# A change to a kernel

A Trainium2 kernel in raw Bass. Each change is traced through the code before it is run; then its result is given, and at the end why.

## The inputs

From the reference program:

~~~python
kernel_name = 'mk_macaron_d2_jaxref_r8_5182d2'
~~~

The reference program's inputs, by name, type and shape:

~~~text
L0_attn_hidden_states: float32 [2, 1024, 256]
L0_attn_Wq: float32 [256, 256]
L0_attn_Wk: float32 [256, 256]
L0_attn_Wv: float32 [256, 256]
L0_attn_Wo: float32 [256, 256]
L0_ffn_proj1: float32 [1024, 256]
L0_ffn_proj1_bias: float32 [1024]
L0_ffn_proj2: float32 [256, 1024]
L0_ffn_proj2_bias: float32 [256]
L0_ffn_gate_w: float32 [256, 8]
L1_attn_Wq: float32 [2048, 256]
L1_attn_Wk: float32 [512, 256]
L1_attn_Wv: float32 [512, 256]
L1_attn_Wo: float32 [256, 2048]
L1_attn_bo: float32 [256]
L1_ffn_W1: float32 [6, 1024, 256]
L1_ffn_B1: float32 [6, 1024]
L1_ffn_W2: float32 [6, 256, 1024]
L1_ffn_B2: float32 [6, 256]
L1_ffn_LN_G: float32 [5, 256]
L1_ffn_LN_B: float32 [5, 256]
~~~

## The kernel

This version passes the check below. Parts that the changes do not touch are left out, as marked.

~~~python
from contextlib import ExitStack
import concourse.bass as bass
import numpy as np
from concourse import mybir
from concourse.alu_op_type import AluOpType as ALU
PART = 128
BATCH, SEQ, DIM = 2, 1024, 256
TOKENS = BATCH * SEQ
HIDDEN = 1024
BLOCKS = 6
CHUNK = 512
CHUNKS = TOKENS // CHUNK
TILES = TOKENS // PART
TPC = CHUNK // PART
KD = DIM // PART
# ... lines 16 to 21 left out
GROUP = 4
GROUPS = BATCH * HEADS // GROUP
QT = SEQ // PART
# ... lines 25 to 42 left out
SECOND_ROT = 6 * KD * HIDDEN - (V_ROWS + QT * DIM + 2 * CHUNK)
# ... lines 44 to 47 left out
def build(nc, a):
# ... lines 49 to 52 left out
    with ctx:
        def sb(name, shape, dt=f32, stack=ctx):
            return stack.enter_context(nc.sbuf_tensor(name, shape, dt))
        def sem(name):
            return ctx.enter_context(nc.semaphore(name))
# ... lines 58 to 62 left out
        xTf = sb("xTf", [PART, KD, CHUNK])
# ... lines 64 to 75 left out
        negmax = sb("negmax", [PART, 2, QT])
        rowsum = sb("rowsum", [PART, 2, QT])
        rowinv = sb("rowinv", [PART, 2, QT])
# ... lines 79 to 92 left out
        v_sb = sb("v_sb", [PART, 2, QT, HD1], f32r, att)
# ... lines 94 to 103 left out
        nmT = sb("nmT", [GROUP * QT, 2, 2, PART], f32r, att)
# ... lines 105 to 109 left out
        ctx_n = sb("ctx_n", [PART, QT, DIM], f32, att)
# ... lines 111 to 125 left out
        ps = ctx.enter_context(nc.psum_tensor("ps", [PART, 8, CHUNK], f32))
        HPS, YPS, TPS = 0, 4, 6
        y_ps = ps[:, YPS:YPS + 2, :].rearrange("p b (t e) -> p (b t) e", e=DIM)
# ... lines 129 to 180 left out
        exp_done = sem("exp_done")
# ... lines 182 to 189 left out
        misc_high = sem("misc_high")
        misc_free = sem("misc_free")
# ... lines 192 to 214 left out
        def walk(p, engine, step):
            def at(blk, c, par, kind):
                return p.g0 + CHUNKS * blk + c, p.s0 + CHUNKS * blk + c, c, blk, par, kind
            def block_steps(blk, par, kind, before):
# ... lines 219 to 221 left out
                elif p.k == 2:
# ... lines 223 to 246 left out
        def wait(e, semaphore, v):
            if positive(v):
                e.wait_ge(semaphore, v)
        def wait_apart(e, *waits):
# ... lines 251 to 254 left out
            for semaphore, v in waits:
                wait(e, semaphore, v)
        def pe_transpose_chunk(pe, s):
            pe.wait_ge(xn_ready, s + 1)
            wait(pe, aff_done, s)
            for k in range(KD):
                for t in range(TPC):
                    last = nc.tensor.transpose(ps[:, TPS + k, t * PART:(t + 1) * PART],
                                               xn[:, t, k * PART:(k + 1) * PART], ident[:])
            last.then_inc(tr_ready, 1)
        def pe_step(pe, p, at, prev):
# ... lines 266 to 272 left out
            def mm1(j):
                wait(pe, gelu_done, HT * g + j + 1 - 4)
                first = True
                for wp, xp in PARTS:
                    for k in range(KD):
                        last = nc.tensor.matmul(
                            ps[:, HPS + j % 4, :],
                            w[par][:, wp, 0, k * HIDDEN + j * PART:k * HIDDEN + (j + 1) * PART],
                            xT[:, xp, k, bass.ds(c * CHUNK, CHUNK)], start=first,
                            stop=(wp, xp) == (0, 0) and k == KD - 1)
                        first = False
                last.then_inc(hid_ready, 1)
            for j in range(HT):
# ... lines 286 to 290 left out
                elif prev is not None:
# ... lines 292 to 298 left out
        def pe_second(pe, at, j):
            g, s, c, blk, par, kind = at
            pe.wait_ge(low_done, HT * g + j + 1)
            for t in range(TPC):
                if j == 0 and t % 2 == 0:
                    wait(pe, y_free, 2 * g - 1 + t // 2)
                for n, (hp, wp) in enumerate(PARTS):
                    last = nc.tensor.matmul(
                        y_ps[:, t, :], hid[:, hp, j % 4, t * PART:(t + 1) * PART],
                        w[par][:, wp, 1, j * DIM:(j + 1) * DIM],
                        start=j == 0 and n == 0 and t % 2 == 0, stop=j == HT - 1 and n == 2,
                        skip_group_check=True)
# ... lines 311 to 320 left out
        def act_affine(act, s, c, row):
            wait_apart(act, (tr_ready, s + 1),
                       (xT_ready, s))
            for k in range(KD):
                last = nc.scalar.activation(xTf[:, k, :], ps[:, TPS + k, :], ACT.Identity,
# ... lines 326 to 329 left out
            nc.scalar.activation(xT[:, 0, :, bass.ds(c * CHUNK, CHUNK)], xTf[:], ACT.Copy)\
                .then_inc(xTh_done, 1)
        def act_step(act, p, at, prev):
            g, s, c, blk, par, kind = at
            def gelu(j):
                wait_apart(act, (hid_ready, HT * g + j + 1),
                           (low_done, HT * g + j + 1 - 4))
                nc.scalar.activation(gel[:, j % 4, :], ps[:, HPS + j % 4, :], ACT.Gelu,
                                     bias=b1[:, bass.ds((p.tab + blk) * HT + j, 1)]).then_inc(gelu_done, 1)
            def high(j):
                act.wait_ge(gelu_done, HT * g + j + 1)
                wait(act, mm2_done, HT * g + j + 1 - 4)
                nc.scalar.activation(hid[:, 0, j % 4, :], gel[:, j % 4, :], ACT.Copy).then_inc(round_done, 1)
# ... lines 343 to 375 left out
        def dve_norm(dve, s, c, inner, xb_made, before, chunks=1, early=False):
# ... lines 377 to 386 left out
            def src(t):
                return rb[:, t, :] if inner else x[:, bass.ds(c * TPC + t, 1), :]
            def statistics():
                for t in range(tiles):
                    last = nc.vector.bn_stats(stats[:, t, :], src(t))
# ... lines 392 to 407 left out
            def apply(chunk):
                assert n[0] == NORM_LINKS
                if not early:
                    wait(dve, tr_ready, s + chunk)
                elif chunk:
                    dve.wait_ge(misc_ready, uses(GROUPS - 1, "n", chunk, 2 * chunk - 1) + 1)
                if not isinstance(xb_made, int) or xb_made > 0:
                    wait(dve, xb_ready, xb_made + chunk)
                for t in range(TPC):
                    at = chunk * TPC + t
                    last = nc.vector.tensor_scalar(xn[:, t, :], src(at), mv[:, at, 0:1], rstd[:, at:at + 1],
                                                   ALU.subtract, ALU.mult)
                last.then_inc(xn_early if early else xn_ready, 1)
            return [statistics, variance, newton, newton, newton] + [lambda k=k: apply(k) for k in range(chunks)]
        def dve_low_input(dve, s, c):
            dve.wait_ge(xTh_done, s + 1)
            chunk = bass.ds(c * CHUNK, CHUNK)
            nc.vector.tensor_tensor(xT[:, 1, :, chunk], xTf[:], xT[:, 0, :, chunk].bitcast(f32),
                                    ALU.subtract).then_inc(xT_ready, 1)
        def dve_step(dve, p, at, prev):
            g, s, c, blk, par, kind = at
            def low(j):
                dve.wait_ge(round_done, HT * g + j + 1)
                nc.vector.tensor_tensor(hid[:, 1, j % 4, :], gel[:, j % 4, :],
                                        hid[:, 0, j % 4, :].bitcast(f32), ALU.subtract).then_inc(low_done, 1)
# ... lines 433 to 510 left out
        def entry_high(act, p, quarters=range(4)):
            act.wait_ge(w_loaded, 16 * (p.n0 + 1))
            for q in quarters:
                nc.scalar.activation(quarter(w[p.n0 % 2][:, 0], q), quarter(entry_raw(p), q), ACT.Copy)\
                    .then_inc(w_high, 1)
        def entry_low(e, engine, p, quarters):
            for q in quarters:
                e.wait_ge(w_high, 4 * p.n0 + q + 1)
                engine.tensor_tensor(quarter(w[p.n0 % 2][:, 1], q), quarter(entry_raw(p), q),
                                     quarter(w[p.n0 % 2][:, 0], q).bitcast(f32), ALU.subtract).then_inc(w_split, 1)
# ... lines 521 to 524 left out
        def act_split(act, p, at):
# ... lines 526 to 528 left out
            nc.scalar.activation(w_flat[1 - par][0][:, cols], wraw_flat[:, cols], ACT.Copy).then_inc(w_high, 1)
        def dve_split(dve, p, at):
# ... lines 531 to 533 left out
            nc.vector.tensor_tensor(w_flat[1 - par][1][:, cols], wraw_flat[:, cols],
                                    w_flat[1 - par][0][:, cols].bitcast(f32), ALU.subtract).then_inc(w_split, 1)
        def pool_post(pool, p, at):
# ... lines 537 to 539 left out
            elif p.l1 and kind == "inner":
# ... lines 541 to 554 left out
        S_PS, AV_PS, MISC_PS = 0, 6, 7
# ... lines 556 to 588 left out
        def which_group(i1):
            return 1 if not isinstance(i1, int) or 0 < i1 < GROUPS - 1 else 2 * (i1 > 0)
# ... lines 591 to 593 left out
        def uses(i1, item, h, n):
            group = i1 + h // GROUP
            return A1_MISC * group + USES[which_group(group)][item, h % GROUP, n]
        def score_banks(qt):
            return (S_PS + qt, 1) if qt < 4 else (S_PS + 2 * (qt % 2), 2)
        def score_view(qt):
            bank, n = score_banks(qt)
            return ps[:, bank:bank + n, :].rearrange("p b n -> p (b n)")[:, 0:(qt + 1) * PART]
        def p_rows(qt):
            whole, at = (p_lo, P_AT(qt)) if qt < 4 else (p_hi, P_AT(qt) - P_AT(4))
            return whole[:, at:at + (qt + 1) * PART]
        BANK_USED = {0: -1, 1: -1, 2: 0, 3: 0, 4: 2, 5: 4, 6: 5, 7: 6}
        def key_tile(m):
            qc, kt = (0, m) if m < 4 else (1, m - 4)
            return qc, kt, max(0, kt - 4 * qc)
        def attention(e, engine, items):
            def run(i1, *span):
                group = [items(e, i1 + over) for over in (-1, 0, 1)]
                ahead = opening_items(e, engine) if isinstance(i1, int) and i1 == 0 else {}
                for item, head, n in in_order(engine, *span):
                    for part in ahead.pop((item, head, n), ()):
                        part()
                    group[head // GROUP + 1][item](head % GROUP, n)
                assert not ahead
            run(0, range(-1, GROUP), 0, 2 * GROUP)
            with e.Fori(1, GROUPS - 1) as i1:
                run(i1, range(GROUP), -1, 2 * GROUP)
            group = [items(e, GROUPS - 1 + over) for over in (-1, 0)]
            closing = closing_items(e, engine)
            for item, head, n in in_order(engine, range(GROUP + 1), -1, GROUP, 0):
                for at in [at for at in closing if at == (item, head, n)]:
                    closing.pop(at)()
                group[head // GROUP + 1][item](head % GROUP, n)
            assert not closing
        def opening_items(e, engine):
            p, at = phase(2), tail(phase(2))
            g, s, c = at[:3]
            if engine == "pe":
                def turned():
                    e.wait_ge(misc_free, uses(0, "w", 0, 1) + 1)
                    pe_transpose_chunk(e, s)
                return {("k", 0, 0): [lambda: pe_second(e, at, HT - 3), lambda: e.wait_ge(aff_done, s)],
                        ("k", 0, 1): [lambda: pe_second(e, at, HT - 2)],
                        ("v", 0, 0): [lambda: pe_second(e, at, HT - 1)],
                        ("t", 0, 0): [lambda: e.wait_ge(y_free, 2 * g + 2)],
                        ("s", 0, 6): [turned],
                        ("m", 0, 0): [lambda: e.wait_ge(aff_done, s + 1)]}
            if engine == "act":
                return {("exp", 0, 6): [lambda: act_affine(e, s, c, 0)]}
            norm = dve_norm(e, s, c, False, xb_before(p, at), s - p.s0 + p.norms0)
            return {("v", 0, 0): [lambda: dve_take(e, p, at)], ("v", 0, 1): norm[:1], ("q", 0, 1): norm[1:2],
                    ("max", 0, 0): norm[2:3], ("max", 0, 1): norm[3:4], ("max", 0, 2): norm[4:5],
                    ("max", 0, 3): norm[5:], ("max", 0, 7): [lambda: dve_low_input(e, s, c)]}
        def closing_items(e, engine):
            p = phase(3)
            if engine == "act":
                return {("high", 3, 10): lambda: entry_high(e, p, (0, 1))}
            if engine == "dve":
                norm = dve_early_norm(e, p)
                def begin():
                    e.wait_ge(misc_free, A1_MISC * (GROUPS - 2))
                    norm[0]()
# ... lines 656 to 661 stand in the diff
            at = {"k": 0, "v": 1, "q": 2 + h, "o": 6 + h}[which] * DIM
            if which == "o":
                return w_o1[:, part, h * DIM:(h + 1) * DIM]
            return w_kvq[:, part, at + k * HD1:at + (k + 1) * HD1]
        A1_PIECE = {"k": 0, "v": 1, "q": 2, "o": 6}
        def pe_att(pe, i1):
            i, b, g = group_of(i1)
            def scores(h, qt):
                u, width = GROUP * i + h, (qt + 1) * PART
                wait(pe, exp_done, QT * u + BANK_USED[qt])
                if qt == 0:
                    pe.wait_ge(misc_free, uses(i1, "q", h, 1) + 1)
                base = score_banks(qt)[0]
                for bank in range((width + CHUNK - 1) // CHUNK):
                    n = min(CHUNK, width - bank * CHUNK)
                    dst = ps[:, base + bank, 0:n]
                    q, k = slice(qt * PART, (qt + 1) * PART), slice(bank * CHUNK, bank * CHUNK + n)
                    diagonal = bank == qt // 4
                    for x3, (qp, kp) in enumerate(PARTS):
                        last = nc.tensor.matmul(dst, q_sb[:, h % 2, qp, q], k_sb[:, kp, k],
                                                start=x3 == 0, stop=x3 == 2 and not diagonal)
                    if diagonal:
                        last = nc.tensor.matmul(ps[:, base + bank, n - PART:n], ident_b[:], mask_b[:],
                                                start=False, stop=True)
                last.then_inc(s_ready, 1)
            def transpose(h, m):
                u, (qc, kt, q0) = GROUP * i + h, key_tile(m)
                if kt == 0:
                    pe.wait_ge(exp_done, QT * u + 4 * qc + 4)
                wait(pe, pt_low, 12 * u + m - 1)
                for qi in range(q0, TPC):
                    last = nc.tensor.transpose(ps[:, T_BANKS[m % 2], qi * PART:(qi + 1) * PART],
                                               p_rows(4 * qc + qi)[:, kt * PART:(kt + 1) * PART], ident[:])
                last.then_inc(pt_ready, 1)
            def product(h, m):
                u, (qc, kt, q0) = GROUP * i + h, key_tile(m)
                if h == 0 and m in (0, 8):
                    pe.wait_ge(misc_free, uses(i1, "w", 0, m // 8) + 1)
                pe.wait_ge(pt_low, 12 * u + m + 1)
                if kt == 0:
                    wait(pe, ctx_low, 2 * u + qc)
                cols = slice(q0 * PART, CHUNK)
                for n, (vp, pp) in enumerate(PARTS):
                    last = nc.tensor.matmul(ps[:, AV_PS, cols], v_sb[:, vp, kt, :], pT[:, pp, m % PT_SLOTS, cols],
                                            start=kt == 0 and n == 0, stop=kt == 3 + 4 * qc and n == 2)
                last.then_inc(av_done, 1)
# ... lines 708 to 718 stand in the diff
                last.then_inc(misc_ready, 1)
            def transpose_early(h, n):
                c, k = n // KD, n % KD
                pe.wait_ge(xn_early, c + 1)
                wait(pe, misc_free, uses(i1, "n", h, n))
                for t in range(TPC):
                    last = nc.tensor.transpose(ps[:, MISC_PS, t * PART:(t + 1) * PART],
                                               xn[:, t, k * PART:(k + 1) * PART], ident[:])
                last.then_inc(misc_ready, 1)
            def transpose_values(h, r):
                wait(pe, misc_free, uses(i1, "w", h, r))
                for t in range(TPC):
                    last = nc.tensor.transpose(ps[:, MISC_PS, t * PART:(t + 1) * PART],
                                               xTf[:, r, t * PART:(t + 1) * PART], ident[:])
                last.then_inc(misc_ready, 1)
            def out_tiles(t0, weight, done):
                for t in range(2):
                    for n, (cp, wp) in enumerate(PARTS):
                        last = nc.tensor.matmul(ps[:, MISC_PS, t * DIM:(t + 1) * DIM],
                                                ctxT[:, cp, (t0 + t) * PART:(t0 + t + 1) * PART], weight(wp),
                                                start=t == 0 and n == 0, stop=n == 2, skip_group_check=True)
                last.then_inc(done, 1)
            def head_output(h, r):
                pe.wait_ge(ctx_low, 2 * (GROUP * i + h) + r // 2 + 1)
                pe.wait_ge(misc_free, uses(i1, "wo", h, r))
                pe.wait_ge(w1_split, 10 * i1 + 6 + h + 1)
                out_tiles(2 * r, lambda wp: a1_piece(wp, "o", h), misc_ready)
            return dict(s=scores, t=transpose, m=product, wo=head_output, w=transpose_values, n=transpose_early,
                        q=lambda h, half: project("q", h, half), k=lambda h, half: project("k", h, half),
                        v=lambda h, half: project("v", h, half))
        def act_att(act, i1):
            i, b, g = group_of(i1)
            def exp(h, qt):
                u = GROUP * i + h
                act.wait_ge(max_ready, QT * u + qt + 1)
                wait(act, pt_ready, 12 * (u - 1) + (12 if qt >= 4 else 4))
                nc.scalar.activation(p_rows(qt), score_view(qt), ACT.Exp,
                                     bias=negmax[:, h % 2, qt:qt + 1],
                                     accum_out=rowsum[:, h % 2, qt:qt + 1]).then_inc(exp_done, 1)
            def high(h, m):
                u, q0 = GROUP * i + h, key_tile(m)[2]
                act.wait_ge(pt_ready, 12 * u + m + 1)
                wait(act, av_done, 12 * u + m + 1 - PT_SLOTS)
                nc.scalar.activation(pT[:, 0, m % PT_SLOTS, q0 * PART:],
                                     ps[:, T_BANKS[m % 2], q0 * PART:],
                                     ACT.Copy).then_inc(pt_high, 1)
            def ctx_part(h, qc):
                u, cols = GROUP * i + h, slice(qc * CHUNK, (qc + 1) * CHUNK)
                act.wait_ge(av_done, 12 * u + 4 + 8 * qc)
                wait(act, misc_ready, uses(i1, "wo", h - 1, 2 * qc + 1) + 1)
                nc.scalar.activation(ctxT[:, 0, cols], ps[:, AV_PS, :], ACT.Copy).then_inc(ctx_high, 1)
            def projected(which, h, half):
                act.wait_ge(misc_ready, uses(i1, which, h, half) + 1)
                if which == "w":
                    wait(act, av_done, 12 * GROUP * i - 4 * (1 - half))
                    dst = v_sb[:, 0, 4 * half:4 * half + 4, :].rearrange("p t n -> p (t n)")
# ... lines 775 to 781 stand in the diff
                nc.scalar.activation(xT[:, 0, k, c * CHUNK:(c + 1) * CHUNK], ps[:, MISC_PS, :], ACT.Copy)\
                    .then_inc(misc_high, 1)
            return dict(exp=exp, high=high, c=ctx_part, n=early,
                        q=lambda h, half: projected("q", h, half), k=lambda h, half: projected("k", h, half),
                        w=lambda h, half: projected("w", h, half))
        def dve_att(dve, i1):
            i, b, g = group_of(i1)
            def maximum(h, qt):
                dve.wait_ge(s_ready, QT * (GROUP * i + h) + qt + 1)
                nc.vector.tensor_reduce(negmax[:, h % 2, qt:qt + 1], score_view(qt), AX.X, ALU.max,
                                        negate=True).then_inc(max_ready, 1)
            def inverse(h, qt):
                dve.wait_ge(exp_done, QT * (GROUP * i + h) + qt + 1)
                nc.vector.reciprocal(rowinv[:, h % 2, qt:qt + 1], rowsum[:, h % 2, qt:qt + 1])\
                    .then_inc(inv_ready, 1)
            def low(h, m):
                q0 = key_tile(m)[2]
                dve.wait_ge(pt_high, 12 * (GROUP * i + h) + m + 1)
                nc.vector.tensor_tensor(pT[:, 1, m % PT_SLOTS, q0 * PART:],
                                        ps[:, T_BANKS[m % 2], q0 * PART:],
                                        pT[:, 0, m % PT_SLOTS, q0 * PART:].bitcast(f32),
                                        ALU.subtract).then_inc(pt_low, 1)
            def ctx_part(h, qc):
                u, cols = GROUP * i + h, slice(qc * CHUNK, (qc + 1) * CHUNK)
                dve.wait_ge(ctx_high, 2 * u + qc + 1)
                nc.vector.tensor_tensor(ctxT[:, 1, cols], ps[:, AV_PS, :],
                                        ctxT[:, 0, cols].bitcast(f32), ALU.subtract).then_inc(ctx_low, 1)
            def projected(which, h, half):
                dve.wait_ge(misc_high, A1_HIGHS * i1 + HIGHS[which_group(i1)][which, h, half] + 1)
# ... lines 811 to 821 stand in the diff
                if h == 0 and r == 0:
                    dve.wait_ge(bo_added, CHUNKS)
                for t in range(2):
                    dst = x[:, bass.ds(b * QT + 2 * r + t, 1), :].rearrange("p o e -> p (o e)")
                    last = nc.vector.scalar_tensor_tensor(dst, ps[:, MISC_PS, t * DIM:(t + 1) * DIM],
                                                          rowinv[:, h % 2, 2 * r + t:2 * r + t + 1], dst,
                                                          ALU.mult, ALU.add)
                last.then_inc(misc_free, 1)
            def early(h, n):
                c, k = n // KD, n % KD
                cols = slice(c * CHUNK, (c + 1) * CHUNK)
                dve.wait_ge(misc_high, A1_HIGHS * i1 + HIGHS[which_group(i1)]["n", h, n] + 1)
                nc.vector.tensor_tensor(xT[:, 1, k, cols], ps[:, MISC_PS, :], xT[:, 0, k, cols].bitcast(f32),
                                        ALU.subtract).then_inc(misc_free, 1)
            return dict(max=maximum, inv=inverse, low=low, c=ctx_part, v=take_values, wo=add_head, n=early,
                        q=lambda h, half: projected("q", h, half),
                        k=lambda h, half: projected("k", h, half), w=lambda h, half: projected("w", h, half))
        def last_use(piece):
            return max(n + 1 for uses_ in USES for (which, h, _), n in uses_.items()
                       if which not in "wn" and piece == A1_PIECE["o" if which == "wo" else which] + h)
        a1_raw = wraw_flat.rearrange("p (n e) -> p n e", e=DIM)
        def pool_split_a1(pool, i, first, pieces=range(10)):
            wait_apart(pool, (w1_loaded, 16 * (i + 1)))
            for piece in pieces:
                tile, at = (w_kvq, piece) if piece < 6 else (w_o1, piece - 6)
                cols = slice(at * DIM, (at + 1) * DIM)
                if not first:
                    wait_apart(pool, (misc_ready, A1_MISC * (i - 1) + last_use(piece)))
                nc.gpsimd.tensor_copy(tile[:, 0, cols], a1_raw[:, piece, :]).then_inc(w1_high, 1)
                pool.wait_ge(w1_high, 10 * i + piece + 1)
                nc.gpsimd.tensor_tensor(tile[:, 1, cols], a1_raw[:, piece, :], tile[:, 0, cols].bitcast(f32),
                                        ALU.subtract).then_inc(w1_split, 1)
        PIECES = [(qk, half) for qk in range(2) for half in range(KD)]
        N_PIECES = BATCH * CHUNKS // 2 * len(PIECES)
        def a0_split(piece):
            if piece == 3:
                return w_o, slice(0, KD * DIM), slice(V_W + KD * DIM, A0_W)
            cols = (slice(V_W, V_W + KD * DIM), slice(0, 2 * KD * DIM), slice(2 * KD * DIM, V_W))[piece]
            return w_qkv, cols, cols
        def rope_pieces(e, body):
            for n in range(N_PIECES):
                chunk, (qk, half) = n // len(PIECES), PIECES[n % len(PIECES)]
                body(n, chunk * CHUNK, chunk * CHUNK % SEQ, qk, half, n % 2)
        def pe_project_a0(pe):
            pe.wait_ge(xT_ready, S_ATT[0])
            def piece(n, token, seq, qk, half, slot):
                if n >= 2:
                    pe.wait_ge(rope_taken, n - 1)
                for swap in range(2):
                    pe.wait_ge(a_low, qk + 2)
                    first = True
                    for wp, xp in PARTS:
                        for k in range(KD):
                            at = ((2 * qk + swap) * KD + k) * DIM + half * PART
                            last = nc.tensor.matmul(ps[:, 2 * slot + swap, :], w_qkv[:, wp, at:at + PART],
                                                    xT[:, xp, k, bass.ds(token, CHUNK)], start=first,
                                                    stop=(wp, xp) == (0, 0) and k == KD - 1)
# ... lines 879 to 881 left out
            def values(t):
                wait(pe, v_taken, t - 3)
                first = True
                for wp, xp in PARTS:
                    for k in range(KD):
                        last = nc.tensor.matmul(ps[:, 4 + t % 4, 0:DIM],
                                                xT[:, xp, k, t * PART:(t + 1) * PART],
                                                w_qkv[:, wp, V_W + k * DIM:V_W + (k + 1) * DIM], start=first,
                                                stop=(wp, xp) == (0, 0) and k == KD - 1)
# ... lines 891 to 895 left out
        def act_split_a0(act):
            act.wait_ge(a_loaded, 16)
            act.wait_ge(mm2_done, HT * CHUNKS)
            for piece in range(4):
                tile, to, of = a0_split(piece)
                nc.scalar.activation(tile[:, 0, to], xb_flat[:, of], ACT.Copy).then_inc(a_high, 1)
        def dve_split_a0(dve):
            for piece in range(4):
                tile, to, of = a0_split(piece)
                dve.wait_ge(a_high, piece + 1)
                nc.vector.tensor_tensor(tile[:, 1, to], xb_flat[:, of], tile[:, 0, to].bitcast(f32), ALU.subtract)\
                    .then_inc(a_low, 1)
        def act_project_a0(act):
            def piece(n, token, seq, qk, half, slot):
                act.wait_ge(v_ready, n + 1)
                nc.scalar.activation(v_f[:, n, 0:HEADS * VW].rearrange("p (h d) -> p h d", h=HEADS)[:, :, 0:HD0],
                                     ps[:, 4 + n % 4, 0:DIM].rearrange("p (h d) -> p h d", h=HEADS),
                                     ACT.Copy).then_inc(v_taken, 1)
# ... lines 914 to 916 left out
                nc.scalar.activation(rope_hl[:, 0, slot, :], rope[:, 2, slot, :], ACT.Copy)\
# ... lines 918 to 920 left out
        def dve_project_a0(dve):
            def low_part(n):
                dve.wait_ge(rope_high, n + 1)
                nc.vector.tensor_tensor(rope_hl[:, 1, n % 2, :], rope[:, 2, n % 2, :],
                                        rope_hl[:, 0, n % 2, :].bitcast(f32), ALU.subtract).then_inc(rope_low, 1)
            def piece(n, token, seq, qk, half, slot):
                dve.wait_ge(proj_ready, n + 1)
                for term in range(2):
                    nc.vector.tensor_tensor(rope[:, term, slot, :], ps[:, 2 * slot + term, :],
# ... lines 930 to 945 left out
                    pool.wait_ge(proj_ready, N_PIECES)
                    pool.wait_ge(v_ready, TILES)
                nc.gpsimd.memset(buffer[:, 1, :, :].bitcast(f32), 1.0).then_inc(k_ones, 1)
        def sp_project_a0(sp, load):
            def load_heads(g):
                if g >= 3:
                    sp.wait_ge(t_ready, T_GROUP * (g - 2))
                b, first = g // GROUP, g % GROUP * GROUP
                for a in range(2):
                    for qk, parts in enumerate(((0, 0, 1), (0, 1, 0))):
                        for r, part in enumerate(parts):
                            row = a * HROW + r * HD0
                            sp.dma_start(QK[g % 3][row:row + HD0, qk, :, :].bitcast(f32),
                                         qk_dram[qk, first * HD0:(first + GROUP) * HD0, part, b * SEQ:(b + 1) * SEQ]
                                         .rearrange("(p a d) n -> a d p n", p=2, a=2)[a]).then_inc(qk_loaded[g % 3], 16)
            def load_maxima(g):
                sp.wait_ge(ring_free, RING.index(("N", g)) + 1)
                for h in range(GROUP):
                    for part in range(2):
                        row = h % 2 * HROW + STACK + part
                        sp.dma_start(QK[g % 3][row:row + 1, 0, h // 2, :].rearrange("o (t n) -> o t n", n=PART)
                                     .bitcast(f32),
                                     nmT[h * QT:(h + 1) * QT, g % 2, part, :].bitcast(f32))\
                            .then_inc(mx_loaded[g % 3], 16)
            def piece(n, token, seq, qk, half, slot):
                sp.wait_ge(rope_low, n + 1)
                sp.dma_start(qk_dram[qk, half * PART:(half + 1) * PART, :, bass.ds(token, CHUNK)],
                             rope_hl[:, :, slot, :].bitcast(f32)).then_inc(rope_stored[slot], 16)
                if n == N_PIECES // 2:
                    for stored in rope_stored:
                        sp.wait_ge(stored, 16 * N_PIECES // 4)
                    sp.wait_ge(k_ones, 1)
                    load_heads(0)
            rope_pieces(sp, piece)
            sp.wait_ge(a_low, 4)
            load(1, 0, xb_raw)
            sp.wait_ge(k_ones, 3)
            for g in (1, 2):
                load_heads(g)
            for stored in rope_stored:
                sp.wait_ge(stored, 16 * N_PIECES // 2)
            for g in range(GROUPS):
# ... lines 988 to 995 stand in the diff
        AV0_PS = 6
        def plan_a0():
            todo, last_t = [], T_GROUP * GROUPS
            def rows_of(j):
                g, (u, p) = j // T_GROUP, divmod(j % T_GROUP, 2)
                todo.append(("U", g, u, p))
                if j % T_GROUP == T_GROUP - 1:
                    todo.append(("J", g))
                if g and j % T_GROUP == 1:
                    todo.append(("N", g - 1))
            for j in range(T_GROUP + AHEAD):
                rows_of(j)
            late, steps = {}, last_t // 2
            def rows_beside(i, half):
                j = T_GROUP + AHEAD + 2 * i + half
                if j < last_t:
                    rows_of(j)
                elif j == last_t + 1:
                    todo.append(("N", GROUPS - 1))
            for i in range(steps + AV_LAG):
                if i < steps:
                    todo += [("T", i // len(TILE_STEPS), i % len(TILE_STEPS), p) for p in range(2)]
                rows_beside(i, 0)
                if i >= AV_LAG:
# ... lines 1020 to 1026 stand in the diff
                            b = g // GROUP
                            for n in range(4):
                                late.setdefault(i + 2 + n // 2, []).append(("E", b, n // 2, n % 2))
                                late.setdefault(i + 4 + n // 2, []).append(("O", b, n))
                rows_beside(i, 1)
                todo += late.pop(i, [])
            for i in sorted(late):
                todo += late[i]
            return todo
        PLAN = plan_a0()
        RING = [item for word in PLAN if word[0] in "UNCEO"
                for item in ([(*word, a) for a in range(2)] if word[0] == "U" else [word])]
        BY_BOTH = [item for item in RING if item[0] in "NE"]
        def run_a0(todo):
            for word in PLAN:
                if word[0] in todo:
                    todo[word[0]](*word[1:])
        def tile_step(s):
            qc, kt = TILE_STEPS[s]
            q0 = max(0, kt - 4 * qc) * PART
            return qc, kt, q0, CHUNK - q0, kt >= 4 * qc
        def row_step(u):
            qt, kc = ROW_STEPS[u]
            return qt, kc, min(CHUNK, (qt + 1) * PART - kc * CHUNK), kc == qt // 4
        def ring_bank(item):
            n = RING.index(item)
            return n, ps[:, RING_PS[n % 3], :]
        def pe_attend_a0(pe):
            def ring(item):
                n, bank = ring_bank(item)
                wait(pe, ring_free, n - 2)
                return bank
            def causal(a, dst, turned, part):
                rows64 = slice(a * HROW, (a + 1) * HROW)
                at = (2 * turned + part) * PART
                return nc.tensor.matmul(dst[:, part * HROW:(part + 1) * HROW], steps_b[rows64, at:at + PART],
                                        steps_b[rows64, 4 * PART:4 * PART + HROW], start=False, stop=part == 1)
            def rows(g, u, p):
                qt, kc, width, diagonal = row_step(u)
                if (u, p) == (0, 0):
                    pe.wait_ge(qk_loaded[g % 3], 192 * (g // 3 + 1))
                dst = [ring(("U", g, u, p, a)) for a in range(2)]
                last = [None, None]
                for a in range(2):
                    stack = slice(a * HROW, a * HROW + STACK)
                    last[a] = nc.tensor.matmul(dst[a][:, 0:width], QK[g % 3][stack, 0, p, qt * PART:(qt + 1) * PART],
                                               QK[g % 3][stack, 1, p, kc * CHUNK:kc * CHUNK + width],
                                               start=True, stop=not diagonal)
                for part in range(2 if diagonal else 0):
                    for a in range(2):
                        last[a] = causal(a, dst[a][:, width - PART:width], 0, part)
                for a in range(2):
                    last[a].then_inc(ring_ready, 1)
            def tiles(g, s, p):
                qc, kt, q0, width, diagonal = tile_step(s)
                i = T_GROUP * g + 2 * s + p
                if (s, p) == (0, 0):
                    pe.wait_ge(mx_loaded[g % 3], 128 * (g // 3 + 1))
                wait(pe, t_exp, i - 1)
                dst = [ps[:, 2 * p + a, 0:width] for a in range(2)]
                for a in range(2):
                    stack = slice(a * HROW, a * HROW + STACK + 2)
                    last = nc.tensor.matmul(dst[a], QK[g % 3][stack, 1, p, kt * PART:(kt + 1) * PART],
                                            QK[g % 3][stack, 0, p, qc * CHUNK + q0:(qc + 1) * CHUNK],
                                            start=True, stop=not diagonal)
                for part in range(2 if diagonal else 0):
                    for a in range(2):
                        last = causal(a, dst[a], 1, part)
                last.then_inc(t_ready, 1)
            def weighted(g, s):
                qc, kt, q0, width, _ = tile_step(s)
                step = len(TILE_STEPS) * g + s
                pe.wait_ge(t_exp, 2 * step + 2)
                if kt == 0:
                    wait(pe, ctx_taken, 2 * g + qc)
                for h in range(GROUP):
                    mine = slice(32 * h, 32 * h + 32)
                    at = (g % GROUP * GROUP + h) * VW
# ... lines 1105 to 1111 stand in the diff
                pe.wait_ge(max_joined, g + 1)
                nc.tensor.transpose(dst[:, 0:PART], nmx[:, g % 2, :], ident[:]).then_inc(ring_ready, 1)
            def turn_context(g, qc):
                dst = ring(("C", g, qc))
                pe.wait_ge(ctx_taken, 2 * g + qc + 1)
                for t in range(TPC):
                    last = nc.tensor.transpose(dst[:, t * PART:(t + 1) * PART],
                                               ctx_raw[:, qc, t * PART:(t + 1) * PART], ident[:])
                last.then_inc(ring_ready, 1)
            def turn_back(b, k, half):
                dst = ring(("E", b, k, half))
                pe.wait_ge(ring_free, RING.index(("C", GROUP * b + GROUP - 1, 1)) + 1)
                for t in range(TPC):
                    last = nc.tensor.transpose(dst[:, t * PART:(t + 1) * PART],
                                               ctx_n[:, TPC * half + t, k * PART:(k + 1) * PART], ident[:])
                last.then_inc(ring_ready, 1)
            def output(b, r):
                dst = ring(("O", b, r))
                pe.wait_ge(ring_free, RING.index(("E", b, 1, 1)) + 1)
                pe.wait_ge(a_low, 4)
                first = True
                for t in range(2):
                    tok = slice((2 * r + t) * PART, (2 * r + t + 1) * PART)
                    for cp, wp in PARTS:
                        for k in range(KD):
                            last = nc.tensor.matmul(dst[:, t * DIM:(t + 1) * DIM], ctxT0[:, cp, k, tok],
                                                    w_o[:, wp, k * DIM:(k + 1) * DIM], start=first,
                                                    stop=(cp, wp) == (0, 0) and k == KD - 1, skip_group_check=True)
                            first = False
                last.then_inc(ring_ready, 1)
            run_a0(dict(U=rows, T=tiles, A=weighted, N=turn_maxima, C=turn_context, E=turn_back, O=output))
        def act_attend_a0(act):
            def tiles(g, s, p):
                width = tile_step(s)[3]
                step = len(TILE_STEPS) * g + s
                act.wait_ge(t_ready, 2 * step + p + 1)
                wait(act, av0_done, step - P_STEPS + 1)
                nc.scalar.activation(pT0[:, step % P_STEPS, 2 * p:2 * p + 2, 0:width],
                                     ps[:, 2 * p:2 * p + 2, 0:width], ACT.Exp).then_inc(t_exp, 1)
            def take_context(g, qc):
                act.wait_ge(av0_done, len(TILE_STEPS) * g + 8 * qc + 4)
                if g:
                    act.wait_ge(ring_ready, RING.index(("C", g - 1, qc)) + 1)
                nc.scalar.activation(ctx_raw[:, qc, :], ps[:, AV0_PS, :], ACT.Copy).then_inc(ctx_taken, 1)
            def high_maxima(g):
                n, src = ring_bank(("N", g))
# ... lines 1158 to 1160 left out
                nc.scalar.activation(nmT[:, g % 2, 0, :], src[0:GROUP * QT, 0:PART], ACT.Copy).then_inc(ring_high, 1)
            def high_context(b, k, half):
                n, src = ring_bank(("E", b, k, half))
# ... lines 1164 to 1166 left out
                nc.scalar.activation(ctxT0[:, 0, k, half * CHUNK:(half + 1) * CHUNK], src, ACT.Copy)\
                    .then_inc(ring_high, 1)
            run_a0(dict(T=tiles, X=take_context, N=high_maxima, E=high_context))
        def dve_attend_a0(dve):
            def rows(g, u, p):
                qt, kc, width, _ = row_step(u)
                for a in range(2):
                    n, src = ring_bank(("U", g, u, p, a))
                    at = (GROUP * kc + 2 * p + a) * QT + qt
                    dve.wait_ge(ring_ready, n + 1)
                    nc.vector.tensor_reduce(nmx[:, g % 2, at:at + 1], src[:, 0:width], AX.X, ALU.max, negate=True)\
                        .then_inc(ring_free, 1)
            def join_maxima(g):
                dve.wait_ge(ring_free, RING.index(("U", g, len(ROW_STEPS) - 1, 1, 1)) + 1)
                low, high = (nmx[:, g % 2, c * GROUP * QT:(c + 1) * GROUP * QT]
                             .rearrange("p (h t) -> p h t", t=QT)[:, :, 4:QT] for c in range(2))
                nc.vector.tensor_tensor(low, low, high, ALU.min).then_inc(max_joined, 1)
            def low_maxima(g):
                _, src = ring_bank(("N", g))
                dve.wait_ge(ring_high, BY_BOTH.index(("N", g)) + 1)
                nc.vector.tensor_tensor(nmT[:, g % 2, 1, :], src[0:GROUP * QT, 0:PART],
                                        nmT[:, g % 2, 0, :].bitcast(f32), ALU.subtract).then_inc(ring_free, 1)
            def normalise(g, qc):
                n, src = ring_bank(("C", g, qc))
                src = src.rearrange("p (t h d) -> p t h d", t=TPC, h=GROUP)
# ... lines 1192 to 1194 left out
                nc.vector.reciprocal(rec[:], src[:, :, :, HD0:HD0 + 1].rearrange("p t h o -> p t (h o)"))\
# ... lines 1196 to 1198 left out
                for t in range(TPC):
                    last = nc.vector.tensor_tensor(
                        ctx_n[:, TPC * qc + t, at:at + GROUP * HD0].rearrange("p (h d) -> p h d", h=GROUP),
                        src[:, t, :, 0:HD0], rec[:, t, :].unsqueeze(2).broadcast_to([PART, GROUP, HD0]), ALU.mult)
                last.then_inc(ring_free, 1)
            def low_context(b, k, half):
                _, src = ring_bank(("E", b, k, half))
                cols = slice(half * CHUNK, (half + 1) * CHUNK)
                dve.wait_ge(ring_high, BY_BOTH.index(("E", b, k, half)) + 1)
                nc.vector.tensor_tensor(ctxT0[:, 1, k, cols], src, ctxT0[:, 0, k, cols].bitcast(f32), ALU.subtract)\
                    .then_inc(ring_free, 1)
            def output(b, r):
                n, src = ring_bank(("O", b, r))
                dst = x[:, b * QT + 2 * r:b * QT + 2 * r + 2, :]
                dve.wait_ge(ring_ready, n + 1)
                nc.vector.tensor_tensor(dst, src.rearrange("p (t e) -> p t e", t=2), dst, ALU.add)\
# ... lines 1215 to 1218 left out
        ATT_END = {0: (ring_free, len(RING)), 1: (misc_free, A1_MISC * GROUPS + 2 * EARLY)}
# ... lines 1220 to 1397 left out
    row, col, half = np.arange(PART)[:, None] % HROW, np.arange(PART)[None], PART // 2
# ... lines 1399 to 1433 left out
~~~

## The check

Each version is built for the chip and then run in the instruction-level simulator with its race detector on. The run must end, and the outputs must be finite and agree with the reference within bounds. A version can fail by a data race, a semaphore race, a deadlock, NaN or inf, wrong values, a read of memory that it has not written, or a refusal by the build. The simulator fills memory that was never written with NaN and refuses most reads of bytes that still belong to an earlier tile.

## Change 1, to the kernel above

~~~diff
--- before.py
+++ after.py
@@ -656,6 +656,8 @@
                 return {("max", 0, 6): begin, ("max", 0, 7): norm[1], ("low", 0, 3): norm[2], ("low", 0, 6): norm[3],
                         ("low", 0, 8): norm[4], ("max", 1, 1): norm[5], ("max", 2, 1): norm[6]}
             return {}
+        def projection_bank(which, half):
+            return S_PS + (which == "v") if which in ("k", "v") and half else MISC_PS
         def group_of(i1):
             return i1, i1 // (GROUPS // BATCH), i1 % (GROUPS // BATCH)
         def a1_piece(part, which, h=0, k=0):
@@ -708,11 +710,16 @@
             def project(which, h, half):
                 pe.wait_ge(w1_split, 10 * i1 + A1_PIECE[which] + h + 1)
                 pe.wait_ge(xT_ready, S_ATT[1] - (2 if isinstance(i1, int) and i1 == 0 else 0))
-                wait(pe, misc_free, uses(i1, which, h, half))
+                if projection_bank(which, half) != MISC_PS:
+                    wait(pe, exp_done, QT * GROUP * i - 1)
+                elif (which, h, half) in (("v", 0, 0), ("q", 0, 0)):
+                    pe.wait_ge(misc_free, uses(i1, which, h, half) - 1)
+                else:
+                    wait(pe, misc_free, uses(i1, which, h, half))
                 first = True
                 for wp, xp in PARTS:
                     for k in range(KD):
-                        last = nc.tensor.matmul(ps[:, MISC_PS, :], a1_piece(wp, which, h, k),
+                        last = nc.tensor.matmul(ps[:, projection_bank(which, half), :], a1_piece(wp, which, h, k),
                                                 xT[:, xp, k, bass.ds(b * SEQ + half * CHUNK, CHUNK)],
                                                 start=first, stop=(wp, xp) == (0, 0) and k == KD - 1)
                         first = False
@@ -775,7 +782,8 @@
                 else:
                     wait(act, s_ready, QT * (GROUP * i + h - (which == "q")))
                     dst = (k_sb if which == "k" else q_sb[:, h % 2])[:, 0, half * CHUNK:(half + 1) * CHUNK]
-                nc.scalar.activation(dst, ps[:, MISC_PS, :], ACT.Copy).then_inc(misc_high, 1)
+                src = ps[:, projection_bank(which, half), :]
+                nc.scalar.activation(dst, src, ACT.Copy).then_inc(misc_high, 1)
             def early(h, n):
                 c, k = n // KD, n % KD
                 act.wait_ge(misc_ready, uses(i1, "n", h, n) + 1)
@@ -811,11 +819,11 @@
                 cols = slice(half * CHUNK, (half + 1) * CHUNK)
                 whole, rest = (v_sb[:, part, 4 * half:4 * half + 4, :].rearrange("p t n -> p (t n)") if which == "w"
                                else (k_sb if which == "k" else q_sb[:, h % 2])[:, part, cols] for part in (0, 1))
-                nc.vector.tensor_tensor(rest, ps[:, MISC_PS, :], whole.bitcast(f32), ALU.subtract)\
-                    .then_inc(misc_free, 1)
+                src = ps[:, projection_bank(which, half), :]
+                nc.vector.tensor_tensor(rest, src, whole.bitcast(f32), ALU.subtract).then_inc(misc_free, 1)
             def take_values(h, half):
                 dve.wait_ge(misc_ready, uses(i1, "v", h, half) + 1)
-                nc.vector.tensor_copy(xTf[:, half, :], ps[:, MISC_PS, :]).then_inc(misc_free, 1)
+                nc.vector.tensor_copy(xTf[:, half, :], ps[:, projection_bank("v", half), :]).then_inc(misc_free, 1)
             def add_head(h, r):
                 dve.wait_ge(misc_ready, uses(i1, "wo", h, r) + 1)
                 dve.wait_ge(inv_ready, QT * (GROUP * i + h) + 2 * r + 2)
@@ -988,8 +996,8 @@
                 load_maxima(g)
                 if 1 <= g < GROUPS - 2:
                     load_heads(g + 2)
-        TILE_STEPS = [(qc, kt) for qc in range(2) for kt in range(4 * qc + 4)]
-        ROW_STEPS = [(3, 0), (2, 0), (1, 0), (0, 0), (7, 1), (6, 1), (5, 1), (4, 1), (4, 0), (5, 0), (6, 0), (7, 0)]
+        TILE_STEPS = [(0, kt) for kt in range(4)] + [(1, kt) for kt in (0, 5, 1, 6, 2, 7, 3, 4)]
+        ROW_STEPS = [(4, 0), (0, 0), (5, 0), (6, 0), (3, 0), (2, 0), (1, 0), (4, 1), (7, 0), (6, 1), (7, 1), (5, 1)]
         T_GROUP = 2 * len(TILE_STEPS)
         AHEAD, AV_LAG = 8, 1
         RING_PS = (4, 5, 7)
@@ -1020,7 +1028,7 @@
                     g, s = divmod(i - AV_LAG, len(TILE_STEPS))
                     todo.append(("A", g, s))
                     qc, kt = TILE_STEPS[s]
-                    if kt == 4 * qc + 3:
+                    if (qc, kt) in ((0, 3), TILE_STEPS[-1]):
                         todo.append(("X", g, qc))
                         late.setdefault(i + 1, []).append(("C", g, qc))
                         if qc and g % GROUP == GROUP - 1:
@@ -1105,7 +1113,7 @@
                     last = nc.tensor.matmul(ps[mine, AV0_PS, q0:q0 + width],
                                             v_f[:, g // GROUP * QT + kt, at:at + 32],
                                             pT0[:, step % P_STEPS, h, 0:width], start=kt == 0,
-                                            stop=kt == 4 * qc + 3, skip_group_check=True)
+                                            stop=(qc, kt) in ((0, 3), TILE_STEPS[-1]), skip_group_check=True)
                 last.then_inc(av0_done, 1)
             def turn_maxima(g):
                 dst = ring(("N", g))
~~~

### Trace

1. The hunks, in order.
 - `projection_bank`: k and v with half 1 go to bank `S_PS + 0` and `S_PS + 1`; everything else stays in bank 7.
 - `project`: new waits (`exp_done`, or `misc_free` one lower for v(0,0) and q(0,0)) and a new destination bank.
 - ACT `projected`, DVE `projected` and `take_values`: the source bank follows.
 - `TILE_STEPS` and `ROW_STEPS`: permuted; they drive QK, pT0, nmx, the ring banks and AV bank 6.
 - The X condition in `plan_a0` and the `stop` in `weighted`.

2. Values of `projection_bank`. The conditional expression binds loosest, so k/1 gives 0+False = 0, v/1 gives 0+True = 1, and k/0, v/0, q and w give 7. `half` is a Python int everywhere, and for "w" the name fails the test and stays at 7, where `transpose_values` writes. The PE writer and its ACT and DVE readers call the same function with the same arguments. One matmul writes 512 fp32 columns, one whole bank, which the Trainium skill's PSUM page allows. ACT and DVE may read PSUM, and each DVE instruction has only one PSUM input.

3. Is bank 0 or 1 still being read by the previous group's scores when k/1 or v/1 writes it? `score_banks` uses 0 and 1 for qt 0 and 1, banks 0-1 together for qt 4 and 6, and banks 2-3 for qt 5 and 7. The last user in a unit is qt 6, whose exp makes `exp_done` 8u+7. With u = 4i-1 that is 32i-1, exactly `QT * GROUP * i - 1`. The DVE maximum of qt 6 comes before that exp through `max_ready`. For i = 1 the wait is 31; exp 7, the 32nd, reads only banks 2 and 3. Both readers are done.

4. For i = 0 the value is -1 and no wait is emitted. Who used banks 0 and 1 last? `mm1` puts j into bank j % 4; taking HT = 8 from HIDDEN/PART, the last users are j = 4 and 5, read by `gelu`. The opening runs `pe_second(e, at, HT - 3)` before k(0,0), with `pe.wait_ge(low_done, HT * g + j + 1)`, j = 5. `low` waits for `round_done`, and `high` for `gelu_done` of that j, so both gelu reads are complete before k/0 and therefore before k/1 and v/1. The matmuls of this opening go to banks 4-5, and `turned` writes 6-7. The group-0 entry holds.

5. Can scores overwrite bank 0 or 1 before k/1 and v/1 have been read? `scores` at qt 0 waits `misc_free >= uses(i1, "q", h, 1) + 1`. Only DVE raises `misc_free` in this phase, once per use. k/1 raises it after the DVE low, itself after ACT's `misc_high`; v/1 after the copy. If both are numbered before q(0,1), they are covered. The opening dictionaries list k, v, then q for PE and v(0,0), v(0,1), q(0,1) for DVE's norm chain, which must run in order. That supports the order k, v, q; `in_order` and `USES` themselves are left out.

6. The lowered waits. With k/0 numbered n, k/1 n+1, v/0 n+2, v/1 n+3, q/0 n+4: v/0 waits n+1, so k/0 is freed from bank 7; q/0 waits n+3, so v/0 is freed. Those are exactly the previous bank-7 users. Group 0: v/0 waits 1, q/0 waits 3. A "wo" or "w" numbered just before v/0 or q/0 would break it. Does w/1 come there? In a later group w/1 waits on ACT for `av_done >= 48i`, all products of the previous head, while q/0 feeds scores that the pipeline starts earlier; the closing chain puts low(0,8) before max(1,1), which suggests that overlap but does not number it. A "wo" just there cannot be excluded: the deciding table is unseen. No printed line shows one.

7. Could the new `exp_done` wait close a cycle? k/0's ACT read waits `s_ready >= 32i`, and previously PE's k/1 waited for k/0 to be freed, so all scores of the previous group were already issued ahead of k/1. exp(3,6) needs max(3,6) and `pt_ready` of the earlier head (12 tiles of head 2). `scores` (0,0) of the new group carries the same value, 8u-1, since `BANK_USED[0]` is -1; the wait is only moved forward by a few PE items. A cycle would need exp(3,6), or something it waits for, to stand behind PE's k/1 or a later PE item; nothing printed shows that.

8. `TILE_STEPS`: still 12, qc 0 with kt 0-3 and qc 1 with kt 0,5,1,6,2,7,3,4. Does accumulation start and end right? Step 4 is (1,0), q0 = 0, width 512, `start=kt == 0`: the whole row of each head's quadrant. Step 5 is kt 5 with q0 = 128, width 384, accumulating onto set bits. Step 11 is kt 4, q0 = 0, and stops. X follows steps 3 and 11; `take_context` waits `12g + 8*qc + 4` = 12g+4 and 12g+12. They match. The `ctx_taken` wait sits on kt 0, still first in each qc. pT0 columns 0:width are written and read under the same step, and `causal` masks the first 128 columns where kt >= 4*qc, as before.

9. `ROW_STEPS`: (4,0),(0,0),(5,0),(6,0),(3,0),(2,0),(1,0),(4,1),(7,0),(6,1),(7,1),(5,1). All eight kc 0 and all four kc 1 pairs appear once. (4,0) has width 512 and no diagonal; (5,1) has width 256 and one. The nmx column depends on (kc, qt), not on u. `join_maxima` waits for the ring item of u = 11, the last, and all earlier reductions precede it on the same counter. `qk_loaded` hangs on u = 0. Ring bank numbers depend on u only, so `RING` has the same shape.

10. Is xTf disturbed by an earlier v? `take_values` keeps its place in the DVE order; only PE may run ahead into banks, and `w` still waits for `uses(i1, "w", h, r)`, which includes both takes.

11. Weighing. The riskiest new access is q(0,0) or v(0,0) into bank 7 under the lowered wait; `pe.wait_ge(misc_free, uses(i1, which, h, half) - 1)` covers its predecessor in the k, v, q order. The reuse of banks 0 and 1 is closed by `exp_done` 32i-1 and by the q/1 wait in `scores`. The permutations keep sets, starts and stops. The forecast is a pass, with a bank-7 race as the remaining risk.

Verdict before the run: it passes the check (chance of passing: 80 in 100).

### Result

The version passed the check. It also gave the right result on a Trainium2 chip.

## Why change 1 passed

A near version deadlocked:

~~~text
DeadlockException: Deadlock detected!
simulate(): machine quiescent with 18 timeline(s) still parked — deadlock:
  Core 0: ACT waits for PE, PE waits for ACT.
  The program has branches, so an instruction said to be still to come may never run.
  Core 0: ACT is stuck at I-1367 (Activation, kernel.py:1163): av0_done (Sem148) is 11 and must be >= 12. PE I-12526 (Matmult, kernel.py:1113) would add 1, but comes 27 
~~~

From that version to this one:

~~~diff
--- before.py
+++ after.py
@@ -1029,5 +1029,5 @@
                     todo.append(("A", g, s))
                     qc, kt = TILE_STEPS[s]
-                    if kt == 4 * qc + 3:
+                    if (qc, kt) in ((0, 3), TILE_STEPS[-1]):
                         todo.append(("X", g, qc))
                         late.setdefault(i + 1, []).append(("C", g, qc))
~~~

The rule comes from the code: `take_context` must not stand in ACT's program ahead of an exponential that the awaited product needs.

With the new `TILE_STEPS`, qc 1 takes kt 0, 5, 1, 6, 2, 7, 3, 4 at steps 4 to 11, so kt 7 is step 9. The near version's `if kt == 4 * qc + 3:` therefore queued X(0,1) after A of step 9, in plan round 10. There ACT waits `12 * 0 + 8 * 1 + 4` = 12 on `av0_done`. ACT had already queued the exponentials of step 10, so PE could finish A(10) and reach 11. A(11) needs `pe.wait_ge(t_exp, 2 * step + 2)` = 24, and the exponentials of step 11 stand behind X on ACT. The message shows this: `av0_done` is 11 and must be at least 12, with ACT and PE waiting for each other. It does not name PE's blocked wait; it is likely `pe.wait_ge(ctx_taken, 2 * g + qc + 1)` = 2 in `turn_context`, queued in round 11.

`(qc, kt) in ((0, 3), TILE_STEPS[-1])` puts X after A(11), in round 12. All 24 exponentials of group 0 then precede it, and PE's A(11) precedes its C. Before the change kt 7 was itself step 11, so the old test was right.

The trace in hindsight. The forecast was right. Step 8 decided it: X follows steps 3 and 11, and `take_context` waits for 12g+4 and 12g+12. It matched counts but did not trace which exponentials ACT queues ahead of X, the risk the near run shows.

Step 9 is false at "Ring bank numbers depend on `u` only": the bank is `RING_PS[n % 3]` with n the item's position in `RING`, which also moves with g, p, a and the N, C, E and O items.

Step 5 is false where it says that the opening dictionaries list q for PE: PE's dictionary has entries for k, v, t, s and m and none for q. Only DVE's names q(0,1), so the order k, v, q has less printed support than the step claims.

Steps 5, 6 and 10 rest on the left-out `USES` and `in_order`, and step 7 on an order that is not printed. The pass settles these doubts for the simulator; the chip run gave right results.

To carry over. When a change permutes a step list, check each test that marks the last step by its value, and trace whether a wait placed there stands ahead of work, on the same engine, that the awaited count needs.
